# A change to a kernel

A Trainium2 kernel in raw Bass. Each change is traced through the code before it is run; then its result is given, and at the end why.

## The inputs

From the reference program:

~~~python
kernel_name = 'mk_vit_tower_cls_d1_tok_img1024_r4_9eadd8'
~~~

The reference program's inputs, by name, type and shape:

~~~text
x: float32 [8, 256, 256, 1]
cls_tok: float32 [1, 1, 256]
L0_tok_Wa: float32 [1024, 1]
L0_tok_ba: float32 [1]
L0_tok_Wd1: float32 [3072, 3]
L0_tok_bd1: float32 [3]
L0_tok_Wd2: float32 [12288, 3]
L0_tok_bd2: float32 [3]
L0_tok_Wd3: float32 [49152, 3]
L0_tok_bd3: float32 [3]
L0_attn_W_qkv: float32 [4, 256, 3072]
L0_attn_W_r: float32 [4, 256, 1024]
L0_attn_W_o: float32 [4, 1024, 256]
L0_attn_u: float32 [16, 64]
L0_attn_v: float32 [16, 64]
L0_attn_ln1_g: float32 [4, 256]
L0_attn_ln1_b: float32 [4, 256]
L0_attn_W_ff1: float32 [4, 256, 1024]
L0_attn_b_ff1: float32 [4, 1024]
L0_attn_W_ff2: float32 [4, 1024, 256]
L0_attn_b_ff2: float32 [4, 256]
L0_attn_ln2_g: float32 [4, 256]
L0_attn_ln2_b: float32 [4, 256]
L0_ffn_macro_w: float32 [256, 4]
L0_ffn_micro_w: float32 [4, 256, 2]
L0_ffn_gate_w: float32 [8, 256, 512]
L0_ffn_up_w: float32 [8, 256, 512]
L0_ffn_down_w: float32 [8, 512, 256]
~~~

## The kernel

This version passes the check below. Parts that the changes do not touch are left out, as marked.

~~~python
from contextlib import ExitStack
import numpy as np
import concourse.bass as bass
from concourse import mybir
F32 = mybir.dt.float32
F16 = mybir.dt.float16
I32 = mybir.dt.int32
ALU = mybir.AluOpType
ACT = mybir.ActivationFunctionType
AX = mybir.AxisListType
P = 128
B = 8
IMG = 256
D = IMG
KC = D // P
S = IMG + 1
CLS = IMG
L, H, DH, DF = 4, 16, 64, 1024
HD = H * DH
NP = HD // P
QT = 2
FC = DF // P
EPS = 1e-5
WS = 16.0
NT = B * QT + 1
E_N, E_F, E_G, E_K = 8, 512, 4, 2
# ... lines 27 to 30 left out
C_QKV, C_R, C_1, C_O, C_2 = 0, 6144, 8192, 10240, 12288
# ... lines 32 to 34 left out
G1, B1, G2, B2, BF2, BF1 = 0, 2, 4, 6, 8, 10
PAR_COLS = 18
BF1W = PAR_COLS
PAR_ALL = BF1W + FC
# ... lines 39 to 63 left out
def token_stage(nc, io, keep):
    NS = 3
    with ExitStack() as ctx:
# ... lines 67 to 74 left out
        bias = sb("gate_bias", [P, 10])
        scale = sb("gate_scale", [P, 10])
# ... lines 77 to 100 left out
        bank = [ctx.enter_context(nc.psum_tensor(f"ta{i}", [P, 512], F32)) for i in range(8)]
        ident, W, u16, wm, rT2, kr16, sel, res_w, par_all, par, cc = (keep[k] for k in (
            "ident", "w", "u16", "wm", "rT2", "kr16", "sel", "res_w", "par_all", "par", "cc"))
# ... lines 104 to 121 left out
        def _(sp):
# ... lines 123 to 126 left out
            sp.dma_start(bias[:, :], io["gate_bias"].partition_broadcast(P)).then_inc(wd_in, 16)
            sp.dma_start(ident[:, :], io["c_ident"]).then_inc(small_in, 16)
            sp.dma_start(cls_row[:, :], io["cls_tok"].partition_broadcast(B)).then_inc(small_in, 16)
            for dst, src in ((uv[:, :, :], io["uv"]), (hmask[:, :, :], io["c_hmask"]), (r_f[:, :, :], io["c_rT"]),
                             (sel[:, :, :], io["c_sel"]), (par_all[:, :, 0:PAR_COLS], io["par"]),
# ... lines 132 to 148 left out
        def _(pool):
# ... lines 150 to 155 left out
            for a, b_, v in ((0, 1, -0.125), (1, 4, 0.125), (4, 7, 0.25), (7, 10, 0.5)):
                pool.memset(scale[:, a:b_], v).then_inc(const_ok, 1)
# ... lines 158 to 160 left out
            step(pool.tensor_scalar(u16[:, :], uv[:, 0, :], WS, None, ALU.mult))
            step(pool.tensor_tensor(uv[:, 1, :], uv[:, 1, :], uv[:, 0, :], ALU.subtract))
            step(pool.tensor_scalar(uv[:, 1, :], uv[:, 1, :], WS, None, ALU.mult))
            step(pool.tensor_tensor(wm[:, :, :], hmask[:, :, :], uv[:, 1, :].unsqueeze(2).broadcast_to([P, NP, 32]), ALU.mult))
            step(pool.tensor_scalar(rT2[:, 0, :, :], r_f[:, :, :], 1.0, None, ALU.mult))
            step(pool.tensor_tensor(rT2[:, 1, :, :], r_f[:, :, :], rT2[:, 0, :, :], ALU.subtract))
            step(pool.tensor_scalar(res_w[:, 0, :], ident[:, :], WS, -WS / D, ALU.mult, ALU.add))
            step(pool.memset(res_w[:, 1, :], -WS / D))
            for i in range(BY_POOL):
                t, c = wst[:, i % NS, :], slice(i * 2048, (i + 1) * 2048)
                pool.wait_ge(w_hi, i + 1)
                pool.tensor_tensor(W[:, 1, c], t, W[:, 0, c], ALU.subtract).then_inc(w_lo, 1)
        @block.scalar
        def _(act):
# ... lines 175 to 181 left out
            def weights_hi(i):
# ... lines 183 to 186 left out
                if i < BY_POOL:
                    act.activation(t, t, ACT.Copy, scale=WS).then_inc(w_scaled, 1)
                    act.wait_ge(w_scaled, i + 1)
                    act.activation(hi, t, ACT.Copy).then_inc(w_hi, 1)
                else:
                    act.activation(hi, t, ACT.Copy, scale=WS).then_inc(w_hi, 1)
# ... lines 193 to 213 left out
            act.activation(rstd[:, 1, :], rstd[:, 0, :], ACT.Exp, scale=-0.5).then_inc(y0_ok, 1)
# ... lines 215 to 222 left out
        def _(v):
# ... lines 224 to 235 left out
            def split_weights(i):
# ... lines 237 to 240 left out
                v.scalar_tensor_tensor(W[:, 1, c], wst[:, i % NS, :], WS, W[:, 0, c],
                                       ALU.mult, ALU.subtract).then_inc(w_lo_v, 1)
            v.wait_ge(img_in, 16)
            src = img[:, :, :, :]
            for lv in range(3):
# ... lines 246 to 248 left out
                step(v.tensor_tensor(hi, src[:, :, :, 0:2 * c:2], src[:, :, :, 1:2 * c:2], ALU.subtract))
                d = det[lv][:, :, :, :].rearrange("p b k (r c) -> p b k r c", c=c)
                for out, x, op in ((app[lv][:, :, :, :], lo, ALU.add), (d[:, :, 0], lo, ALU.subtract),
                                   (d[:, :, 1], hi, ALU.add), (d[:, :, 2], hi, ALU.subtract)):
# ... lines 253 to 270 left out
            step(v.tensor_tensor(z[:, :, :], bank[0][:, 0:B * 10].rearrange("p (b m) -> p b m", m=10), bc(scale[:, :], 10), ALU.mult))
            step(v.tensor_scalar(bias[:, 0:1], bias[:, 0:1], -1.0, None, ALU.mult))
            step(v.tensor_tensor(z[:, :, :], z[:, :, :], bc(bias[:, :], 10), ALU.add))
            z3 = z[:, :, 1:10].rearrange("p b (l k) -> p b l k", k=3)
            step(v.tensor_reduce(top[:, :, :], z3, AX.X, ALU.max))
            v.tensor_tensor(z3, z3, top[:, :, :].unsqueeze(3).broadcast_to([P, B, 3, 3]), ALU.subtract).then_inc(logit_ok, 1)
# ... lines 277 to 295 left out
            for lv in (2, 1, 0):
# ... lines 297 to 300 left out
                for out, x, y in ((lo, a, d[:, :, 0]), (hi, d[:, :, 1], d[:, :, 2])):
                    step(v.tensor_tensor(out[:, :, 0:r:2, :], x, y, ALU.add), False)
                    step(v.tensor_tensor(out[:, :, 1:r:2, :], x, y, ALU.subtract), False)
# ... lines 304 to 306 left out
                step(v.tensor_tensor(dst[:, :, :, 1:2 * c:2], lo, hi, ALU.subtract))
# ... lines 308 to 313 left out
            step(v.tensor_scalar(par_all[:, :, BF1W:BF1W + FC], par_all[:, :, BF1:BF1 + FC], WS, None, ALU.mult))
            step(v.tensor_copy(par[:, :], par_all[:, 0, :]))
# ... lines 316 to 320 left out
            for b in range(B + 1):
# ... lines 322 to 327 left out
                v.tensor_tensor(dst, src, hi, ALU.subtract).then_inc(lo_ok, 1)
# ... lines 329 to 332 left out
        def _(pe):
# ... lines 334 to 338 left out
            for j in range(NP):
                if j >= 2:
                    pe.wait_ge(kr_ok, j - 1)
                for i, (k, a, m) in enumerate((k, a, m) for k in range(KC) for a, m in ((0, 0), (0, 1), (1, 0))):
                    c = C_R + k * HD + j * P
# ... lines 344 to 367 left out
def layer_norm_rows(v, step, x, out, stats, mv, rstd, var_ok, y0_ok):
# ... lines 369 to 381 left out
    for t in range(NT):
        step(v.tensor_scalar(out[0:rows(t), t, :], x[0:rows(t), t, :], mv[0:rows(t), t, 0:1], rstd[0:rows(t), 1, t:t + 1],
                             ALU.subtract, ALU.mult), t == NT - 1)
# ... lines 385 to 402 left out
VBD_COPY = H * HD + H * DH
VBD_IMAGE = 3 * VBD_COPY
def vbd_rows(vbd, b, j):
    return vbd[b, :].rearrange("(c n) -> c n", c=3)[:, 4 * j * HD:4 * (j + 1) * HD].rearrange("c (i n) -> c i n", i=4)
def vbd_diagonal(vbd, copy):
    first = copy * VBD_COPY
    return vbd[:, first:first + H * (HD + DH)].rearrange("b (h n) -> b h n", h=H)[:, :, 0:DH]
class Kind:
    def __init__(self, first, last, last_layer, opening, final):
        self.first, self.last, self.last_layer = first, last, last_layer
        self.ln2 = not opening
        self.next = not final
# ... lines 415 to 417 left out
MIDDLE = Kind(False, False, False, False, False)
# ... lines 419 to 427 left out
ORDER = tuple(range(C_R // SPLIT, C_1 // SPLIT)) + tuple(range(C_R // SPLIT)) + tuple(range(C_1 // SPLIT, PLAIN))
def kind_of(g):
# ... lines 430 to 434 left out
    return CLOSING if b == B - 1 else MIDDLE
def chunk_plan(b, kind):
    if kind.first:
        return (("we", None, E_CHUNKS, False),)
    if kind is MIDDLE:
        return (("w", PLAIN + (b - 1) * 2, 2, True), ("w", (b - 1) * 6, 6, False))
    if kind is CLOSING:
        return (("w", PLAIN + 12, 2, True), ("w", 36, 4, False), ("w", PLAIN + 14, 2, True))
    if kind is TAIL:
        return (("we", L * E_CHUNKS + (b - 1) * 8, 8, False),)
    return ()
# ... lines 446 to 449 left out
def attention_stage(nc, io, keep):
    with ExitStack() as ctx:
        sb = lambda n, s, d=F32: ctx.enter_context(nc.sbuf_tensor(n, s, d))
        sem = lambda n: ctx.enter_context(nc.semaphore(n))
        W, ident, hcls, u16, wm, rT2, kr16, sel, res_w, par_all, par, cc = (keep[k] for k in (
            "w", "ident", "hcls", "u16", "wm", "rT2", "kr16", "sel", "res_w", "par_all", "par", "cc"))
# ... lines 456 to 466 left out
        vs = sb("vs", [P, 2, QT, HD], F16)
        vbd = sb("vbd", [P, HD], F16)
# ... lines 469 to 479 left out
        hid = pt[:, 0:4, :, :, :].rearrange("p h t k s -> p (h t k s)").rearrange("p (t f s) -> p t f s", t=2, f=FC)
# ... lines 481 to 484 left out
        vcl = o2[0:B, :, :, :].rearrange("b t c s -> b (t c s)")[:, 0:2 * HD].rearrange("b (t n) -> b t n", t=2)
        x = sb("x", [P, KC, S])
        sq = sb("sq", [P, KC, S])
        y = sb("y", [P, S])
        t1 = sb("t1", [P, S])
        rel = sb("rel", [P, 2, S])
# ... lines 491 to 494 left out
        bank = [ctx.enter_context(nc.psum_tensor(f"bk{i}", [P, 512], F32)) for i in range(8)]
# ... lines 496 to 501 left out
        w_sem = {n: sem(n) for n in ("w_qk_in", "w_v_in", "w_r_in", "w_o_in", "w_1_in", "w_2_in")}
        vcls_done, kr_done, cc_done, proj_done, v_done = map(sem, ("vcls_done", "kr_done", "cc_done", "proj_done", "v_done"))
# ... lines 504 to 506 left out
        vcls_hi, kr_ok, q_ok, v_hi, ecol_ok = map(sem, ("vcls_hi", "kr_ok", "q_ok", "v_hi", "ecol_ok"))
        e_ok, ec_ok, p_hi, pc_hi, key_hi, rb_ok, o_hi = map(sem, ("e_ok", "ec_ok", "p_hi", "pc_hi", "key_hi", "rb_ok", "o_hi"))
        sq1_ok, ln1_ok, y1_ok, z1_hi, relu_ok, ff1_hi = map(sem, ("sq1_ok", "ln1_ok", "y1_ok", "z1_hi", "relu_ok", "ff1_hi"))
        sq2_ok, ln2_ok, y2_ok, z2_hi = map(sem, ("sq2_ok", "ln2_ok", "y2_ok", "z2_hi"))
        cc_ok, vcls_lo, k_ok, v_lo = map(sem, ("cc_ok", "vcls_lo", "k_ok", "v_lo"))
        qbd_ok, sc_ok, s_ok, p_lo, pc_lo, rs_ok, key_lo, on_ok, o_lo = map(sem, (
            "qbd_ok", "sc_ok", "s_ok", "p_lo", "pc_lo", "rs_ok", "key_lo", "on_ok", "o_lo"))
        par_ok, x1_ok, sum1_ok, newton1, z1_ok, z1_lo, rel_ok, ff1_lo = map(sem, (
            "par_ok", "x1_ok", "sum1_ok", "newton1", "z1_ok", "z1_lo", "rel_ok", "ff1_lo"))
        x2_ok, sum2_ok, vy_ok, sum_ok, mean_ok = map(sem, ("x2_ok", "sum2_ok", "vy_ok", "chunk_sum_ok", "chunk_mean_ok"))
        proj_hi, proj_lo, newton2, scaled2, z2_ok, z2_lo, hcls_ok = map(sem, (
            "proj_hi", "proj_lo", "newton2", "scaled2", "z2_ok", "z2_lo", "hcls_ok"))
        split_in = [sem("split_in0"), sem("split_in1")]
        split_out = [sem("split_out0"), sem("split_out1")]
        scaled, split_hi, split_lo = map(sem, ("scaled", "split_hi", "split_lo"))
        CONST = 6
        SCORE = 1.0 / (DH ** 0.5 * WS * WS)
        block = ctx.enter_context(nc.Block())
        TERMS = ((0, 0), (0, 1), (1, 0))
        OB = (7, 0, 2)
        RB = (1, 6)
        VB = (6, 7, 0, 1)
        FB = (2, 6, 7)
        wcol = lambda t, base, k, n, m: W[:, t, base + k * n + m * P:base + k * n + (m + 1) * P]
        chunk_at = lambda s: s // 2 + NP * (s % 2)
        def slots(h, kind):
# ... lines 533 to 542 stand in the diff
            sp.dma_start(flat(hin), io["hd"][0]).then_inc(hin_in, 16)
            sp.dma_start(lo_row[:, :], io["c_lo_row"]).then_inc(lo_row_in, 16)
            sp.wait_ge(const_ok, CONST)
            for b in range(B):
                sp.dma_start(io["vbd"][b, :].rearrange("(p n) -> p n", p=3 * (H + 1)), vbd[0:3 * (H + 1), :]).then_inc(zero_out, 16)
            sp.wait_ge(zero_out, 16 * B)
            count = sp.alloc_register("sp_count")
            def hold(signal, n):
                if not isinstance(n, int):
                    sp.reg_mov(count, n)
                    n = count
                sp.wait_ge(const_ok, CONST)
                sp.wait_ge(signal, n)
            def store_vcls(atl):
                hold(vcls_lo, atl(2, 2))
                for copy, t in enumerate((0, 0, 1)):
                    sp.dma_start(vbd_diagonal(io["vbd"], copy), vcl[:, t, :].rearrange("b (h d) -> b h d", h=H)).then_inc(vbd_out, 16)
                hold(vbd_out, atl(48, 48))
            def stack(at, part):
                hold(proj_lo, at(16, 8 * part + 8))
                if not isinstance(at.g, int) or at.g:
                    hold(s_done, at(32, 16 * part - 16))
                c0 = NP // 2 * part
                for a in range(2):
                    rows = slice(64 * a, 64 * a + 64)
                    for dst, src, lo in ((qs, rq, (0, 1)), (kh, rk, (0, 0)), (kl, rk, (1, 1))):
                        for half in range(2):
                            sp.dma_start(dst[64 * half:64 * half + 64, 2 * c0 + a:2 * c0 + NP:2, :],
                                         src[rows, lo[half], c0:c0 + NP // 2, :]).then_inc(stack_in, 16)
            def chunk_list(l, b, kind):
                out = []
                for name, base, n, _ in chunk_plan(b, kind):
                    for i in range(n):
                        if name == "we":
                            j = (l * E_CHUNKS if base is None else base) + i
                            out.append((io["we"][j], io["we_split"][j]))
                        else:
                            j = base + i if base + i >= PLAIN else ORDER[base + i]
                            out.append((io["w"][l + 1, j], io["w_split"][l + 1, :, :, bass.ds(j * SPLIT, SPLIT)]))
                return out
            def load_w(name, a, b, layer):
                sp.dma_start(W[:, :, a:b], io["w_split"][layer, :, :, a:b]).then_inc(w_sem[name], 16)
            def load_vbd(g):
                hold(o_done, 8 * g)
                for j in range(4):
# ... lines 588 to 593 stand in the diff
                sp.dma_start(flat(hres), io["hd"][g % B]).then_inc(hres_in, 16)
            def body(at, l, b, kind):
                n0 = chunks_before(at, l, kind)
                at1 = At(sp, at.g + 1)
                plan = chunk_list(l, b, kind)
                after = kind_of(at.g + 1) if kind.next else None
                def load_chunk(c):
                    hold(split_lo, n0 * 2 + (c - 1) if c >= 2 else n0 * 2)
                    sp.dma_start(wf[:, c % 2, :], plan[c][0]).then_inc(split_in[c % 2], 16)
                def store_chunk(c):
                    hold(split_lo, n0 * 2 + (c + 1))
                    sp.dma_start(plan[c][1], wh[:, c % 2, :, :]).then_inc(split_out[c % 2], 16)
                    if c + 2 < len(plan):
                        load_chunk(c + 2)
                if kind is CLOSING:
                    for k in range(KC):
                        c = C_QKV + k * 3 * HD + 2 * HD
                        load_w("w_v_in", c, c + HD, l + 1)
                for c in range(2 if plan else 0):
                    load_chunk(c)
                if kind.entry:
                    load_w("w_o_in", C_O, C_2, l)
                    load_w("w_1_in", C_1, C_O, l)
                    hold(ff2_done, at(2, 0))
                    load_w("w_2_in", C_2, W_COLS, l)
                if kind is MIDDLE and b == B - 2:
                    for i in range(2):
                        hold(split_out[i], n0 * 16)
                    load_w("w_r_in", C_R, C_1, l + 1)
                if kind.next and not kind.closing:
                    stack(at1, 0)
                if kind.ln2:
                    store(at, (B if kind.entry else b) - 1)
                if kind.closing:
                    stack(at1, 0)
# ... lines 629 to 636 stand in the diff
                        load_w("w_qk_in", c, c + 2 * HD, l + 1)
                late = max(len(plan) - 3, 0)
                for c in range(late):
                    store_chunk(c)
                if kind.next:
                    if not after.entry:
# ... lines 643 to 648 stand in the diff
                    load_hres(at.g + 1)
                if kind is CLOSING or (kind is MIDDLE and b == B - 2):
                    for i in range(2):
                        hold(split_out[i], (n0 + len(plan) // 2) * 16)
            def store(at, b):
                hold(z2_lo, at(2, 0))
                hold(hd_out, at(16, -16))
                sp.dma_start(io["hd"][b], flat(hout)).then_inc(hd_out, 16)
            store_vcls(At(sp, 0))
            for part in range(2):
                stack(At(sp, 0), part)
            load_vbd(0)
            load_hres(0)
            load_hin(0)
            iterations(sp, body)
            store(At(sp, L * B), B - 1)
            sp.wait_ge(hd_out, 16 * L * B)
# ... lines 666 to 668 left out
        def _(pool):
# ... lines 670 to 676 left out
            def split_projection(at, s):
                j = chunk_at(s)
                dst = rq if j < NP else rk
                n = at.put(count, 8, s // 2 + 1)
                pool.wait_ge(const_ok, CONST)
                pool.wait_ge(q_ok if j < NP else k_ok, n)
                pool.tensor_scalar(dst[:, 0, j % NP, :], rel[:, s % 2, :], 1.0, 1.0, ALU.mult, ALU.mult).then_inc(proj_hi, 1)
                pool.wait_ge(proj_hi, at(16, s + 1))
                pool.tensor_tensor(dst[:, 1, j % NP, :], rel[:, s % 2, :], dst[:, 0, j % NP, :], ALU.subtract).then_inc(proj_lo, 1)
# ... lines 686 to 694 left out
            def ln2_normalise(at):
                for k in range(KC):
                    pool.wait_ge(newton2, at(3, 0))
                    pool.tensor_tensor(x[:, k, :], x[:, k, :], y[:, :], ALU.mult).then_inc(scaled2, 1)
            def ln2_gain(at):
                for k in range(KC):
                    n = at.put(count, 2, k - 1)
                    pool.wait_ge(const_ok, CONST)
                    pool.wait_ge(scaled2, n)
                    pool.tensor_scalar(x[:, k, :], x[:, k, :], par[:, G2 + k:G2 + k + 1], par[:, B2 + k:B2 + k + 1],
                                       ALU.mult, ALU.add).then_inc(z2_ok, 1)
            def ln2_lo(at, b):
                for k in range(KC):
                    pool.wait_ge(z2_hi, at(2, k - 1))
                    pool.tensor_tensor(hout[:, 1, k, :], x[:, k, :], hout[:, 0, k, :], ALU.subtract).then_inc(z2_lo, 1)
                n = at.put(count, 2, 0)
# ... lines 711 to 721 stand in the diff
                            centred_before += 1
                            m = at.put(count2, 2, centred_before - 2)
                        pool.wait_ge(const_ok, CONST)
                        pool.wait_ge(split_in[i], count)
                        if centred:
                            pool.wait_ge(mean_ok, m)
                            pool.tensor_scalar(wf[:, i, :], wf[:, i, :], WS, row_mean[:, i:i + 1], ALU.mult, ALU.add).then_inc(scaled, 1)
                        else:
                            pool.tensor_scalar(wf[:, i, :], wf[:, i, :], WS, 1.0, ALU.mult, ALU.mult).then_inc(scaled, 1)
                        pool.reg_mov(count, n0 * 2 + (c + 1))
                        pool.reg_mov(count2, n0 * 16 + 16 * (c // 2))
                        pool.wait_ge(const_ok, CONST)
                        pool.wait_ge(scaled, count)
                        pool.wait_ge(split_out[i], count2)
                        pool.tensor_scalar(wh[:, i, 0, :], wf[:, i, :], 1.0, 1.0, ALU.mult, ALU.mult).then_inc(split_hi, 1)
                        pool.wait_ge(split_hi, n0 * 2 + (c + 1))
                        pool.tensor_tensor(wh[:, i, 1, :], wf[:, i, :], wh[:, i, 0, :], ALU.subtract).then_inc(split_lo, 1)
                        c += 1
            for s in range(2 * NP):
                split_projection(At(pool, 0), s)
            def body(at, l, b, kind):
                at1 = At(pool, at.g + 1)
                for h in range(H):
                    for s in slots(h, kind):
                        split_projection(at1, s)
                    if h == 3 and kind.ln2:
                        ln2_newton(at)
                    if h == 4 and kind.ln2:
                        ln2_normalise(at)
                    if h == 5 and kind.ln2:
# ... lines 752 to 759 stand in the diff
            ln2_gain(At(pool, L * B))
            ln2_lo(At(pool, L * B), B - 1)
        @block.tensor
        def _(pe):
            mm = pe.matmul
            count = pe.alloc_register("pe_count")
            def project(at, s):
                if s >= 2 or not isinstance(at.g, int) or at.g:
                    pe.wait_ge(q_ok if s % 2 == 0 else k_ok, at(8, s // 2))
                for i, (k, (a, m)) in enumerate((k, t) for k in range(KC) for t in TERMS):
                    r = mm(bank[4 + s % 2][:, 0:S], wcol(a, C_QKV, k, 3 * HD, chunk_at(s)), hin[:, m, k, :], start=i == 0, stop=i == 5)
                r.then_inc(proj_done, 1)
            def project_r(atl, j):
                if j >= 2:
                    pe.wait_ge(kr_ok, atl(8, j - 1))
                for i, (k, (a, m)) in enumerate((k, t) for k in range(KC) for t in TERMS):
                    r = mm(bank[4 + j % 2][:, 0:S], wcol(a, C_R, k, HD, j), rT2[:, m, k, :], start=i == 0, stop=i == 5)
                r.then_inc(kr_done, 1)
            def project_v(at, u):
                tt, half = divmod(u, 2)
                c0 = C_QKV + 2 * HD + half * 512
                for i, (k, (a, m)) in enumerate((k, t) for k in range(KC) for t in TERMS):
                    r = mm(bank[VB[u]][:, :], hin[:, m, k, tt * P:(tt + 1) * P],
                           W[:, a, c0 + k * 3 * HD:c0 + k * 3 * HD + 512], start=i == 0, stop=i == 5)
                r.then_inc(v_done, 1)
            def class_v():
                for half in range(2):
                    c0 = C_QKV + 2 * HD + half * 512
                    for i, (k, (a, m)) in enumerate((k, t) for k in range(KC) for t in TERMS):
                        r = mm(bank[6 + half][0:B, :], hcls[:, m, k, :], W[:, a, c0 + k * 3 * HD:c0 + k * 3 * HD + 512],
# ... lines 790 to 822 left out
            for s in range(2 * NP):
                project(first, s)
# ... lines 825 to 827 left out
            def body(at, l, b, kind):
                at1 = At(pe, at.g + 1)
# ... lines 830 to 840 left out
                for h in range(H):
# ... lines 842 to 854 left out
                    if 0 in slots(h, kind):
                        pe.wait_ge(hin_in, at(16, 32))
                        if kind.closing:
                            pe.wait_ge(kr_ok, atl(8, 8))
                            pe.wait_ge(w_sem["w_qk_in"], atl1(32, 0))
                    for s in slots(h, kind):
                        project(at1, s)
# ... lines 862 to 911 left out
                if kind.entry:
                    pe.wait_ge(w_sem["w_o_in"], atl(16, 0))
                for m_ in range(KC):
                    for i, k in ((i, k) for i in range(2) for k in range(KC)):
                        mm(bank[4 + m_][:, 0:S], res_w[:, int(k != m_), :], hres[:, i, k, :], start=i + k == 0, stop=False)
                    for c in range(NP):
                        if m_ == 0:
                            pe.wait_ge(o_lo, at(8, c + 1))
                        for i, (a, m) in enumerate(TERMS):
                            r = mm(bank[4 + m_][:, 0:S], wcol(a, C_O, c, D, m_), o2[:, m, c, :], start=False, stop=(c == NP - 1 and i == 2))
                    r.then_inc(wo_done, 1)
                if kind.closing:
                    pe.wait_ge(w_sem["w_v_in"], atl1(32, 0))
                if kind.next:
                    project_v(at1, 0)
                variance(sum1_ok, at(1, 1), 3, var1_done)
# ... lines 928 to 933 stand in the diff
                for j in range(FC):
                    if kind.next and 1 <= j <= 2:
                        pe.wait_ge(v_lo, at1(4, j))
                    if j >= 3:
                        pe.wait_ge(ff1_hi, at(8, j - 2))
                        if j % 2:
                            pe.wait_ge(rel_ok, at(4, (j - 3) // 2 + 1))
                    for i, (k, (a, m)) in enumerate((k, t) for k in range(KC) for t in TERMS):
                        r = mm(bank[FB[j % 3]][:, 0:S], wcol(a, C_1, k, DF, j), hmid[:, m, k, :], start=i == 0, stop=i == 5)
# ... lines 943 to 948 stand in the diff
                            pe.wait_ge(ff1_lo, at(8, c + 1))
                        for i, (a, m) in enumerate(TERMS):
                            r = mm(bank[4 + m_][:, 0:S], wcol(a, C_2, c, D, m_), hid[:, m, c, :], start=c + i == 0, stop=(c == FC - 1 and i == 2))
                    r.then_inc(ff2_done, 1)
            iterations(pe, body)
            variance(sum2_ok, L * B, 7, var2_done)
        @block.scalar
        def _(act):
            def take_q(at, s):
                act.wait_ge(proj_done, at(16, s + 1))
                if s or not isinstance(at.g, int) or at.g:
                    act.wait_ge(proj_lo, at(16, s - 1))
                j = chunk_at(s)
                act.activation(rel[:, s % 2, :], bank[4 + s % 2][:, 0:S], ACT.Identity, bias=u16[:, j:j + 1]).then_inc(q_ok, 1)
            def v_part(at, u):
                act.wait_ge(v_done, at(4, u + 1))
# ... lines 965 to 970 left out
            def first_rstd(var_done, n, bk, log_ok, y_ok):
                act.wait_ge(var_done, n)
                act.activation(y[:, :], bank[bk][:, 0:S], ACT.Ln, bias=eps[:, 0:1]).then_inc(log_ok, 1)
                act.wait_ge(log_ok, n)
                act.activation(y[:, :], y[:, :], ACT.Exp, scale=-0.5).then_inc(y_ok, 1)
# ... lines 976 to 994 left out
            for s in range(0, 2 * NP, 2):
                take_q(first, s)
# ... lines 997 to 1004 left out
            def body(at, l, b, kind):
                at1, atl, atl1 = At(act, at.g + 1), At(act, l), At(act, l + 1)
                act.wait_ge(sc_ok, at(1, 1))
                act.activation(ec[:, :], ec[:, :], ACT.Exp, bias=nbc[:, 0:1], scale=-1.0, accum_out=sumc[:, 0:1]).then_inc(ec_ok, 1)
                for h in range(H):
                    for qt in range(QT):
                        act.wait_ge(s_ok, at(32, 2 * h + qt + 1))
                        act.activation(E[:, h % 2, qt, :], E[:, h % 2, qt, :], ACT.Exp, bias=nb[:, 2 * h + qt:2 * h + qt + 1],
                                       scale=-1.0, accum_out=sums[:, qt, h:h + 1]).then_inc(e_ok, 1)
                    for s in slots(h, kind):
                        if s % 2 == 0:
                            take_q(at1, s)
# ... lines 1017 to 1037 left out
                for c in range(NP):
                    act.wait_ge(rb_done, at(8, c + 1))
                    if c >= 2:
                        act.wait_ge(on_ok, at(8, c - 1))
                    act.activation(sq[:, c % 2, :], bank[RB[c % 2]][:, 0:S], ACT.Copy, scale=1.0 / WS).then_inc(rb_ok, 1)
                    if c:
                        o_part(at, c - 1)
                o_part(at, NP - 1)
                for m in range(KC):
                    act.wait_ge(wo_done, at(2, m + 1))
                    act.activation(sq[:, m, :], bank[4 + m][:, 0:S], ACT.Square, scale=1.0 / WS).then_inc(sq1_ok, 1)
                if kind.next:
                    v_part(at1, 0)
                first_rstd(var1_done, at(1, 1), 3, ln1_ok, y1_ok)
                if kind.next:
                    v_part(at1, 1)
                for k in range(KC):
# ... lines 1055 to 1070 stand in the diff
            iterations(act, body)
            first_rstd(var2_done, L * B, 7, ln2_ok, y2_ok)
            ln2_hi(At(act, L * B))
        @block.vector
        def _(v):
            count = v.alloc_register("dve_count")
            def take_k(at, s):
                j = chunk_at(s)
                v.wait_ge(proj_done, at(16, s + 1))
                v.wait_ge(proj_lo, at(16, s - 1))
                v.tensor_tensor(rel[:, s % 2, :], bank[4 + s % 2][:, 0:S], kr16[:, j - NP, :], ALU.add).then_inc(k_ok, 1)
            def v_part(at, u):
                v.wait_ge(v_hi, at(4, u + 1))
                tt, half = divmod(u, 2)
                c = slice(half * 512, half * 512 + 512)
                v.tensor_tensor(vs[:, 1, tt, c], bank[VB[u]][:, :], vs[:, 0, tt, c], ALU.subtract).then_inc(v_lo, 1)
            def class_v(atl):
                for half in range(2):
                    v.wait_ge(vcls_hi, atl(2, half + 1))
                    c = slice(half * 512, half * 512 + 512)
                    v.tensor_tensor(vcl[:, 1, c], bank[6 + half][0:B, :], vcl[:, 0, c], ALU.subtract).then_inc(vcls_lo, 1)
            def class_q(at):
                v.wait_ge(proj_lo, at(16, 16))
# ... lines 1094 to 1105 left out
            def sum_squares(ready, n, done):
                v.wait_ge(ready, n)
                v.tensor_tensor(t1[:, :], sq[:, 0, :], sq[:, 1, :], ALU.add).then_inc(done, 1)
# ... lines 1109 to 1114 left out
            for s in range(1, 2 * NP, 2):
                take_k(first, s)
# ... lines 1117 to 1119 left out
            def p_part(at, h):
                v.wait_ge(p_hi, at(16, h + 1))
                v.tensor_tensor(pt[:, h, 1, :, 0:IMG], bank[2 + h % 2][:, :].rearrange("p (k s) -> p k s", k=QT),
                                pt[:, h, 0, :, 0:IMG], ALU.subtract).then_inc(p_lo, 1)
# ... lines 1124 to 1126 left out
            def o_part(at, c):
                v.wait_ge(o_hi, at(8, c + 1))
                v.tensor_tensor(o2[:, 1, c, :], x[:, c % 2, :], o2[:, 0, c, :], ALU.subtract).then_inc(o_lo, 1)
            def chunk_mean(at, l, kind, c, k):
# ... lines 1131 to 1135 left out
                v.tensor_scalar(row_mean[:, i:i + 1], row_mean[:, i:i + 1], -WS / SPLIT, None, ALU.mult).then_inc(mean_ok, 1)
            def body(at, l, b, kind):
                at1, atl, atl1 = At(v, at.g + 1), At(v, l), At(v, l + 1)
# ... lines 1139 to 1144 left out
                for h in range(H):
# ... lines 1146 to 1156 left out
                    for s in slots(h, kind):
                        if s % 2:
                            take_k(at1, s)
# ... lines 1160 to 1163 left out
                    if h == 3:
                        v.wait_ge(pc_hi, at(1, 1))
                        v.tensor_tensor(by_quad(pt[:, :, 1, :, CLS]), class_rows(bank[6][:, 0:QT * P].rearrange("p (k w) -> p k w", k=QT)),
                                        by_quad(pt[:, :, 0, :, CLS]), ALU.subtract).then_inc(pc_lo, 1)
# ... lines 1168 to 1189 left out
                if kind is MIDDLE or kind is CLOSING:
                    chunk_mean(at, l, kind, 0, 0)
                    chunk_mean(at, l, kind, 1, 1)
                for c in range(NP):
# ... lines 1194 to 1197 left out
                    v.tensor_tensor(x[:, c % 2, :], bank[OB[c % 3]][:, 0:S], sq[:, c % 2, :], ALU.mult).then_inc(on_ok, 1)
# ... lines 1199 to 1201 left out
                if kind.entry:
                    v.wait_ge(z2_lo, at(2, 0))
                    v.tensor_copy(par[:, :], par_all[:, l, :]).then_inc(par_ok, 1)
                    v.wait_ge(par_ok, atl(1, 0))
                v.wait_ge(o_lo, at(8, 8))
                for m in range(KC):
                    if m == KC - 1:
                        sum_squares(sq1_ok, at(2, 2), sum1_ok)
                    v.wait_ge(sq1_ok, at(2, m + 1))
                    v.tensor_scalar(x[:, m, :], bank[4 + m][:, 0:S], 1.0 / WS, None, ALU.mult).then_inc(x1_ok, 1)
                if kind.next:
                    v_part(at1, 0)
                variance_y(y1_ok, at(1, 1), 3, newton1)
                v.wait_ge(newton1, at(3, 1))
                v.scalar_tensor_tensor(t1[:, :], t1[:, :], -0.5, y[:, :], ALU.mult, ALU.mult).then_inc(newton1, 1)
                v.wait_ge(newton1, at(3, 2))
                v.scalar_tensor_tensor(y[:, :], t1[:, :], 1.5, y[:, :], ALU.add, ALU.mult).then_inc(newton1, 1)
                v.wait_ge(newton1, at(3, 3))
                v.wait_ge(x1_ok, at(2, 2))
                for k in range(KC):
                    v.scalar_tensor_tensor(x[:, k, :], x[:, k, :], par[:, G1 + k:G1 + k + 1], y[:, :], ALU.mult, ALU.mult).then_inc(z1_ok, 1)
                for k in range(KC):
                    v.wait_ge(z1_hi, at(2, k + 1))
                    v.scalar_tensor_tensor(hmid[:, 1, k, :], x[:, k, :], par[:, B1 + k:B1 + k + 1], hmid[:, 0, k, :],
# ... lines 1226 to 1231 stand in the diff
                def hidden_lo(j):
# ... lines 1233 to 1247 stand in the diff
                hidden_lo(FC - 1)
                if kind.next:
                    v_part(at1, 2)
                    v_part(at1, 3)
                    class_q(at1)
                v.wait_ge(z1_lo, at(2, 2))
                for m in range(KC):
                    if m == KC - 1:
                        sum_squares(sq2_ok, at(2, 2), sum2_ok)
                    v.wait_ge(sq2_ok, at(2, m + 1))
                    v.tensor_scalar(x[:, m, :], bank[4 + m][:, 0:S], 1.0 / WS, par[:, BF2 + m:BF2 + m + 1], ALU.mult, ALU.add).then_inc(x2_ok, 1)
            iterations(v, body)
            variance_y(y2_ok, L * B, 7, vy_ok)
def expert_stage(nc, io, keep):
    with ExitStack() as ctx:
        sb = lambda n, s, d=F32: ctx.enter_context(nc.sbuf_tensor(n, s, d))
        sem = lambda n: ctx.enter_context(nc.semaphore(n))
# ... lines 1265 to 1307 left out
        hid = sb("hidden", [P, E_K, 2, E_F], F16)
        bank = [ctx.enter_context(nc.psum_tensor(f"ex{i}", [P, 512], F32)) for i in range(8)]
# ... lines 1310 to 1339 left out
        def _(sp):
# ... lines 1341 to 1352 left out
            def hold(signal, n):
                if not isinstance(n, int):
                    sp.reg_mov(count, n)
                    n = count
                sp.wait_ge(zero_ok, ZEROS)
                sp.wait_ge(signal, n)
            def load(j, parity):
                sp.dma_start(xs[:, parity, :], io["xs"][bass.ds(j * P, P), :]).then_inc(xs_in[parity], 16)
            def tile(at, parity, last):
                if not isinstance(at.g, int):
                    hold(x_done, at(1, 1))
                    hold(h_ok[1], at(1, 1))
                    load(at(1, 2), parity)
                hold(y_ok, at(1, 1))
# ... lines 1367 to 1378 left out
        def _(pool):
# ... lines 1380 to 1396 left out
        def _(act):
# ... lines 1398 to 1401 left out
            act.activation(rstd[:, 1, :], rstd[:, 0, :], ACT.Exp, scale=-0.5).then_inc(y0_ok, 1)
# ... lines 1403 to 1409 left out
            act.activation(s_[:, 0:NT - 1, :], bank[1][:, 0:(NT - 1) * n].rearrange("p (t n) -> p t n", n=n), ACT.Exp, scale=-1.0 / WS).then_inc(rexp_ok, 1)
            act.activation(s_[0:B, NT - 1, :], bank[1][0:B, (NT - 1) * n:NT * n], ACT.Exp, scale=-1.0 / WS).then_inc(rexp_ok, 1)
# ... lines 1412 to 1415 left out
            def silu(at, k):
                act.wait_ge(gu_done[k], at(1, 1))
                act.wait_ge(h_ok[k], at(1, 0))
                act.activation(gs[:, k, :], bank[2 * k][:, :], ACT.Silu, scale=1.0 / WS).then_inc(silu_ok[k], 1)
            def hidden_hi(at, k):
                act.wait_ge(t_done[k], at(1, 1))
                act.activation(hid[:, k, 0, :], bank[4 + k][:, :], ACT.Copy).then_inc(hid_hi[k], 1)
# ... lines 1423 to 1435 left out
        def _(v):
# ... lines 1437 to 1444 left out
            step(v.tensor_scalar(rw[:, :, :], rw[:, :, :], WS, None, ALU.mult))
            step(v.tensor_copy(rw2[:, 0, :, :], rw[:, :, :]))
            step(v.tensor_tensor(rw2[:, 1, :, :], rw[:, :, :], rw2[:, 0, :, :], ALU.subtract))
# ... lines 1448 to 1461 left out
            for b in range(B + 1):
                v.wait_ge(xt_hi, b + 1)
                src, dst = images(b)
                v.tensor_tensor(dst(1), src, dst(0), ALU.subtract).then_inc(xt_lo, 1)
# ... lines 1466 to 1472 left out
            for i in range(E_G):
                step(v.tensor_tensor(eq[:, :, i:i + 1], eq[:, :, i:i + 1], rem[:, :, :], ALU.mult))
                step(v.tensor_tensor(rem[:, :, :], rem[:, :, :], eq[:, :, i:i + 1], ALU.subtract))
# ... lines 1476 to 1494 left out
            step(v.tensor_tensor(base[:, :], end[:, :], tiles_n[:, :], ALU.subtract))
            step(v.tensor_scalar(base[:, :], base[:, :], float(P), None, ALU.mult))
            step(v.tensor_tensor(place[:, :, :], tg(2), upto_n, ALU.add))
            step(v.tensor_tensor(place[:, :, :], place[:, :, :], total[:, :, :], ALU.subtract))
# ... lines 1499 to 1520 left out
            def rows_lo(at, parity):
                v.wait_ge(x_hi, at(1, 1))
                v.tensor_tensor(xt[:, parity, 1, :, :].rearrange("p k s -> p (k s)"), bank[7][:, 0:D],
                                xt[:, parity, 0, :, :].rearrange("p k s -> p (k s)"), ALU.subtract).then_inc(x_lo, 1)
# ... lines 1525 to 1529 left out
            def hidden_lo(at, k):
                v.wait_ge(hid_hi[k], at(1, 1))
                v.tensor_tensor(hid[:, k, 1, :], bank[4 + k][:, :], hid[:, k, 0, :], ALU.subtract).then_inc(hid_lo[k], 1)
            def tile(at, parity, last):
# ... lines 1534 to 1546 left out
                v.tensor_scalar(ys[:, parity, :], bank[6][:, 0:D], 1.0 / (WS * WS), None, ALU.mult).then_inc(y_ok, 1)
# ... lines 1548 to 1556 left out
        def _(pe):
# ... lines 1558 to 1615 left out
            def down(at, k, g):
# ... lines 1617 to 1619 left out
                for i, (f, (a, m)) in enumerate((f, t) for f in range(EFC) for t in TERMS):
                    w = we[:, bass.ds(g * E_K + k, 1), DOWN + f, a, :].rearrange("p e c -> p (e c)")
                    r = mm(bank[6][:, 0:D], hid[:, k, m, f * P:(f + 1) * P], w, start=k + i == 0, stop=(k == E_K - 1 and i == EFC * 3 - 1))
                if k == E_K - 1:
                    r.then_inc(down_done, 1)
            def tile(at, parity, last):
# ... lines 1626 to 1629 left out
                if not last:
                    at1 = At(pe, at.g + 1)
                    gate_up(at1, 1 - parity, 0, pe.snap(of_tile[1 - parity], min_val=0, max_val=E_G - 1))
# ... lines 1633 to 1649 left out
def clear(nc, semaphores):
    with nc.Block() as block:
        @block.gpsimd
        def _(pool):
            for s in semaphores:
                pool.sem_clear(s)
def vit_tower(nc, io):
# ... lines 1657 to 1660 left out
    io["cc"] = nc.dram_tensor("cc_dram", [H * S], F32, kind="Internal").ap()
# ... lines 1662 to 1666 left out
    with ExitStack() as ctx:
        sb = lambda n, s, d=F32: ctx.enter_context(nc.sbuf_tensor(n, s, d))
        keep = {"ident": sb("ident", [P, P])}
        with ExitStack() as inner:
            keep["w"] = inner.enter_context(nc.sbuf_tensor("w_sb", [P, 2, W_COLS], F16))
# ... lines 1672 to 1681 left out
            held("par", [P, PAR_ALL])
# ... lines 1683 to 1685 left out
def laid_out(i):
# ... lines 1687 to 1692 left out
    a = {
# ... lines 1694 to 1700 left out
        "par": np.concatenate([by_col(g("L0_attn_" + n)) for n in ("ln1_g", "ln1_b", "ln2_g", "ln2_b", "b_ff2", "b_ff1")], axis=2).transpose(1, 0, 2),
        "b2": g("L0_attn_b_ff2").reshape(-1),
        "uv": np.stack([g("L0_attn_" + n).reshape(NP, P).T for n in ("u", "v")], axis=1),
# ... lines 1704 to 1718 left out
~~~

## The check

Each version is built for the chip and then run in the instruction-level simulator with its race detector on. The run must end, and the outputs must be finite and agree with the reference within bounds. A version can fail by a data race, a semaphore race, a deadlock, NaN or inf, wrong values, a read of memory that it has not written, or a refusal by the build. The simulator fills memory that was never written with NaN and refuses most reads of bytes that still belong to an earlier tile.

## Change 1, to the kernel above

~~~diff
--- before.py
+++ after.py
@@ -533,10 +533,11 @@
             if not kind.next:
                 return ()
             if not kind.closing:
-                return (h,)
-            return tuple(i - NP for i in range((3 * h + 1) // 2, (3 * h + 4) // 2) if i >= NP)
+                return (h,) if h < LATE[0] else ()
+            return tuple(i - NP for i in range((3 * h + 1) // 2, (3 * h + 4) // 2) if NP <= i < NP + LATE[0])
         def position_slots(h, kind):
             return tuple(i for i in range((3 * h + 1) // 2, (3 * h + 4) // 2) if i < NP) if kind.closing else ()
+        LATE = (2 * NP - 2, 2 * NP - 1)
         flat = lambda t: t[:, :, :, :].rearrange("p t k s -> p (t k s)")
         @block.sync
         def _(sp):
@@ -588,6 +589,7 @@
                     sp.dma_start(vbd[32 * j:32 * j + 12, :], vbd_rows(io["vbd"], g % B, j)).then_inc(vbd_in, 16)
             def load_hin(g):
                 hold(v_done, 4 * g + 4)
+                hold(proj_done, 16 * g + 16)
                 sp.dma_start(flat(hin), io["hd"][(g + 1) % B]).then_inc(hin_in, 16)
             def load_hres(g):
                 hold(ff1_done, 8 * g)
@@ -629,8 +631,6 @@
                 if kind.entry:
                     store_vcls(At(sp, l))
                     load_vbd(at.g)
-                if kind.next:
-                    stack(at1, 1)
                 if kind is MIDDLE and b == B - 2:
                     for k in range(KC):
                         c = C_QKV + k * 3 * HD
@@ -643,6 +643,7 @@
                         load_vbd(at.g + 1)
                     if after.next:
                         load_hin(at.g + 1)
+                    stack(at1, 1)
                 for c in range(late, len(plan)):
                     store_chunk(c)
                 if kind.next:
@@ -711,11 +712,14 @@
                 pool.wait_ge(const_ok, CONST)
                 pool.wait_ge(z2_lo, n)
                 pool.tensor_copy(hcls[:, :, :, b], hout[:, :, :, CLS]).then_inc(hcls_ok, 1)
-            def split_chunks(at, l, b, kind):
+            def split_chunks(at, l, b, kind, late_splits):
                 n0 = chunks_before(at, l, kind)
                 c = centred_before = 0
+                late = max(sum(n for _, _, n, _ in chunk_plan(b, kind)) - 3, 0)
                 for _, _, n, centred in chunk_plan(b, kind):
                     for _ in range(n):
+                        if c == late:
+                            late_splits()
                         i = c % 2
                         pool.reg_mov(count, n0 * 16 + 16 * (c // 2 + 1))
                         if centred:
@@ -752,8 +756,12 @@
                         ln2_gain(at)
                     if h == 9 and kind.ln2:
                         ln2_lo(at, (B if kind.entry else b) - 1)
-                if chunk_plan(b, kind):
-                    split_chunks(at, l, b, kind)
+                if kind.next:
+                    late_splits = lambda: [split_projection(at1, s) for s in LATE]
+                    if chunk_plan(b, kind):
+                        split_chunks(at, l, b, kind, late_splits)
+                    else:
+                        late_splits()
             iterations(pool, body)
             ln2_newton(At(pool, L * B))
             ln2_normalise(At(pool, L * B))
@@ -928,6 +936,10 @@
                 if kind.next:
                     for u in range(1, 4):
                         project_v(at1, u)
+                    pe.wait_ge(sq1_ok, at(2, 2))
+                    pe.wait_ge(x1_ok, at(2, 2))
+                    for s in LATE:
+                        project(at1, s)
                 pe.wait_ge(z1_lo, at(2, 2))
                 if kind.entry:
                     pe.wait_ge(w_sem["w_1_in"], atl(16, 0))
@@ -943,6 +955,9 @@
                     r.then_inc(ff1_done, 1)
                 if kind.entry:
                     pe.wait_ge(w_sem["w_2_in"], atl(16, 0))
+                if kind.next:
+                    pe.wait_ge(q_ok, at1(8, 8))
+                    pe.wait_ge(k_ok, at1(8, 8))
                 for m_ in range(KC):
                     for c in range(FC):
                         if m_ == 0:
@@ -1055,16 +1070,17 @@
                     act.wait_ge(z1_ok, at(2, k + 1))
                     act.activation(hmid[:, 0, k, :], x[:, k, :], ACT.Identity, bias=par[:, B1 + k:B1 + k + 1]).then_inc(z1_hi, 1)
                 if kind.next:
-                    act.wait_ge(proj_lo, at1(16, 16))
+                    take_q(at1, LATE[0])
                 for j in range(FC):
                     act.wait_ge(ff1_done, at(8, j + 1))
                     if j % 2:
                         act.wait_ge(ff1_lo, at(8, j - 1))
-                        act.activation(rel[:, 1, :], bank[FB[j % 3]][:, 0:S], ACT.Relu, bias=par[:, BF1 + j:BF1 + j + 1], scale=1.0 / WS).then_inc(relu_ok, 1)
+                        act.activation(sq[:, 1, :], bank[FB[j % 3]][:, 0:S], ACT.Relu, bias=par[:, BF1 + j:BF1 + j + 1], scale=1.0 / WS).then_inc(relu_ok, 1)
                     act.activation(hid[:, 0, j, :], bank[FB[j % 3]][:, 0:S], ACT.Relu, bias=par[:, BF1 + j:BF1 + j + 1], scale=1.0 / WS).then_inc(ff1_hi, 1)
                 if kind.next:
                     v_part(at1, 2)
                     v_part(at1, 3)
+                act.wait_ge(ff1_lo, at(8, 8))
                 for m in range(KC):
                     act.wait_ge(ff2_done, at(2, m + 1))
                     act.activation(sq[:, m, :], bank[4 + m][:, 0:S], ACT.Square, bias=par[:, BF2 + m:BF2 + m + 1], scale=1.0 / WS).then_inc(sq2_ok, 1)
@@ -1226,6 +1242,7 @@
                                            ALU.add, ALU.subtract).then_inc(z1_lo, 1)
                 if kind.next:
                     v_part(at1, 1)
+                    take_k(at1, LATE[1])
                 if kind is CLOSING:
                     chunk_mean(at, l, kind, 6, 2)
                     chunk_mean(at, l, kind, 7, 3)
@@ -1233,15 +1250,15 @@
                     v.wait_ge(ff1_hi, at(8, j + 1))
                     if j % 2:
                         v.wait_ge(relu_ok, at(4, j // 2 + 1))
-                        v.tensor_tensor(hid[:, 1, j, :], rel[:, 1, :], hid[:, 0, j, :], ALU.subtract).then_inc(ff1_lo, 1)
+                        v.tensor_tensor(hid[:, 1, j, :], sq[:, 1, :], hid[:, 0, j, :], ALU.subtract).then_inc(ff1_lo, 1)
                     else:
                         v.wait_ge(rel_ok, at(4, j // 2 + 1))
-                        v.scalar_tensor_tensor(hid[:, 1, j, :], rel[:, 0, :], 1.0 / WS, hid[:, 0, j, :],
+                        v.scalar_tensor_tensor(hid[:, 1, j, :], sq[:, 0, :], 1.0 / WS, hid[:, 0, j, :],
                                                ALU.mult, ALU.subtract).then_inc(ff1_lo, 1)
                 for j in range(0, FC, 2):
                     v.wait_ge(ff1_hi, at(8, j + 1))
                     v.wait_ge(ff1_lo, at(8, max(j - 1, 0)))
-                    v.tensor_scalar(rel[:, 0, :], bank[FB[j % 3]][:, 0:S], par[:, BF1W + j:BF1W + j + 1], 0.0, ALU.add, ALU.max).then_inc(rel_ok, 1)
+                    v.tensor_scalar(sq[:, 0, :], bank[FB[j % 3]][:, 0:S], par[:, BF1W + j:BF1W + j + 1], 0.0, ALU.add, ALU.max).then_inc(rel_ok, 1)
                     if j:
                         hidden_lo(j - 1)
                     hidden_lo(j)
~~~

### Trace

1. The hunks, in order.
- `slots`: now 14 slots (0..13) in both forms; `LATE = (14, 15)`.
- `load_hin`: adds `hold(proj_done, 16*g+16)` before `hin` is overwritten.
- SP body: removes `stack(at1, 1)` ahead of the `w_qk_in` load of `W`, and puts it back after `load_hin`.
- Pool `split_chunks`: runs the splits of slots 14 and 15 (`rq`/`rk`, `rel`, `proj_hi`, `proj_lo`) before chunk `late`.
- PE: `project(at1, 14)` and `project(at1, 15)` into banks 4 and 5 after `project_v`; new waits on `q_ok`/`k_ok` before the second feed-forward product.
- ACT: `take_q(at1, 14)`; ReLU scratch moves from `rel[:,1]` to `sq[:,1]`; new `ff1_lo` wait.
- DVE: `take_k(at1, 15)`; scratch moves from `rel[:,0]` to `sq[:,0]`.

2. Do the slots still cover 0..15 once each? Non-closing bodies give h = 0..13, one slot each. For a closing body, h=5 gives range(8, 9), so slot 0; h=6 gives range(9, 11), slots 1 and 2; the filter `NP <= i < NP + 14` stops at i=21, slot 13. Adding 14 and 15 makes the set complete. `chunk_at(14)` = 7 and `chunk_at(15)` = 7 + 8 = 15, legal columns of the QK part of `W`.

3. Banks 4 and 5. Slot 14 writes `bank[4]`, which held the output projection. Its readers are ACT Square (`sq1_ok`) and DVE (`x1_ok`), and PE waits for both at `at(2, 2)`. Afterwards the second feed-forward product writes the same banks. Could it meet `take_q` or `take_k`? `pe.wait_ge(q_ok, at1(8, 8))` and the matching `k_ok` wait close that. The first feed-forward product uses banks 2, 6, 7, apart from 4 and 5.

4. `rel`. `take_q` for 14 writes `rel[:,0]` after `proj_lo >= at1(16, 13)`, so slot 12's reader is done. `take_k` for 15 waits for 14 splits, so slot 13's is done. The next body's slot 0 waits for `at1(16, -1)` in its own numbering, which is slot 14 split. No overlap.

5. `sq` as scratch. ACT's first `sq[:,1]` ReLU (j=1) follows `ff1_done`, which follows `z1_lo`, which follows the DVE sum of `sq` in queue and data order. Later odd ReLUs wait for `ff1_lo >= at(8, j-1)`: for j=3 that is 2, so `hidden_lo(1)` has read. DVE's `sq[:,0]` write for j=2 waits for `ff1_lo` 1, so `hidden_lo(0)` has read. The final Squares overwrite both halves after `ff1_lo >= at(8, 8)`. These close.

6. Can the new order deadlock? MIDDLE has 8 chunks, so `late` = 5. SP stores chunks 0..4, loading up to 6, then holds on `proj_done` and `proj_lo` for slots 14 and 15. Pool splits chunks 0..4, then does the late splits before chunk 5. Those need `take_q` and `take_k`, which need PE's late products, which need `sq1_ok`, `x1_ok` and earlier slots. None of these needs chunk 5 stored. In CLOSING, `chunk_mean` of chunk 7 needs `load_chunk(7)`, issued in `store_chunk(5)` after `stack(at1, 1)`; `take_k(at1, 15)` stands before that mean on DVE and `take_q` before the ReLUs on ACT. Chunk 5 is not centred. No cycle shows.

7. `hin`. Late products read it after `project_v`. `load_hin(at.g + 1)` holds `proj_done >= 16*(g+1) + 16`, all sixteen of at1. Closed by the added hold.

8. The removed `stack(at1, 1)`: which waits went with it? Its first line is `hold(proj_lo, at1(16, 16))`: all sixteen projections of the next image had been computed and split. In the old order the statement right after it was, for `kind is MIDDLE and b == B - 2`, the loop over k with `load_w("w_qk_in", c, c + 2 * HD, l + 1)`. That DMA writes `W[:, :, c:c + 2048]`, the whole Q and K part for both k, with the next layer's weights.

9. Who reads those columns at b = 6? Body b=6 projects image 7 of the same layer l. Next-layer weights are awaited only in the closing body, by `pe.wait_ge(w_sem["w_qk_in"], atl1(32, 0))`. So slots 14 and 15 of body 6 read `wcol(a, C_QKV, k, 3 * HD, 7)` and `wcol(a, C_QKV, k, 3 * HD, 15)`, which must still be layer l.

10. What does SP wait for before this load now? In body 6: `load_chunk(0)` and `load_chunk(1)` with `split_lo >= n0 * 2`, and the `split_out` holds at `n0 * 16` before `w_r_in` (all earlier chunks); `stack(at1, 0)` with `proj_lo >= at1(16, 8)` and `s_done >= at1(32, -16)`; `store` with `z2_lo >= at(2, 0)` and `hd_out`. `kind.entry` work does not apply at b=6. `s_done` at half the heads and `z2_lo`, made by Pool at h=9, order at best slots up to about 9. Slots 14 and 15 are issued after the attention output projection and `project_v(at1, 3)`. The new `proj_done` hold stands in `load_hin`, after the load and after `store_chunk(0..4)`. Could an `io["w_split"]` dependency delay the load? No `hold` stands between `store` and it in the printed code.

11. Does PE hold back anything? `project` waits for `q_ok` or `k_ok` and nothing about `W`; the DMA waits for nothing about PE's late products. The DMA write of `W` and the matmul reads are therefore unordered. SP reaches the load around the tenth head, so the DMA normally lands before the late products, which would also give image 7 mixed-layer Q and K. The Trainium skill says DMA engines do not wait on semaphores: any semaphore wait happens on the issuing sequencer before dispatch, and none there covers this pair.

12. Is any fault met earlier? Bodies 0..5 of layer 0 do not issue this load, and steps 2 to 7 found nothing there. The chunk-plan length of the `first` kind rests on an unprinted `E_CHUNKS`, but `late = max(n - 3, 0)` is always reached. `sq` shapes are the same [P, S] as `rel`, and F32, so no operand rule changes.

13. Forecast: in layer 0, body b=6, the `w_qk_in` DMA should be reported against PE's reads of the QK weights, since moving `stack(at1, 1)` removed the only wait for all sixteen projections. Wrong values would be the consequence if the detector stayed silent; the race is met first.

Verdict before the run: it fails with a data race (chance of passing: 4 in 100).

### Result

The version failed with a data race.

~~~text
RaceCondition: Single-core race (core 0)
WRITE(w_sb) without proper synchronization with prior op READ(w_sb) which is PE instruction #3655, but this WRITE is only synchronized with PE instructions through #3645. The current op is SDMA packets on HWDGE queue of SP (qSPDynamicHW) engines 0,1,2,3,4,5,6,7,8,9,10,11,12,13,14,15 (#376 on engine 0).
Prior Instruction I-15114 :  PE Matmult out=[dt.float32@bk4_set:[[512, 128], [1, 257]]] in=[dt.float16@hin_set+514:[[1028, 128], [1, 257]], dt.float16@w_sb_set+640:[[28672, 128], [1, 128]]] start_tensor_calc=False stop_tensor_calc=False tile_size=(128, 128) tile_position=(0, 0) 
Current Instruction I-1441 :  SP DMACopy out=[dt.float16@w_sb_set:[[28672, 128], [14336, 2], [1, 2048]]] in=[dt.float16@w_split_dram_set+3670016:[[14336, 256], [1, 1], [1, 2048]]] queue=qSPDynamicHW mode=Copy oob_is_err=True cce_op=AluOpType.bypass single_packet=False ant_dge_precooked=False  update:S[w_qk_in]+=16
~~~

## Trying a fix

Steps 8 to 11 found it. Source offset 3670016 = 256 * 14336 selects layer 1; the DMA starts at column 0. PE #3655 reads column 640, chunk 5, into `bk4`: slot 10, sooner than the named slots 14 and 15. SP must await all sixteen products before this load.

~~~diff
--- before.py
+++ after.py
@@ -633,4 +633,5 @@
                     load_vbd(at.g)
                 if kind is MIDDLE and b == B - 2:
+                    hold(proj_done, at1(16, 16))
                     for k in range(KC):
                         c = C_QKV + k * 3 * HD
~~~

`proj_done` rises on the last matmul of each slot, so `at1(16, 16)` puts every layer-l read of Q and K columns before both DMAs. The new risk is a deadlock, as SP now waits before `store_chunk(0)`. Late products need `sq1_ok` and `x1_ok`; the DVE means before them need only chunks 0 and 1, already loaded. Pool's late splits are not awaited there. Another race hidden by this one, in left-out lines, remains possible. Chance of passing: 83 in 100.

The patched version passed the check.

The pass confirms that the new hold orders the load behind all sixteen products and that SP's wait there causes no deadlock; the patched version was not run on a chip. The patch cures the fault and keeps every hunk of the change. In body 6, `store_chunk(0)` to `store_chunk(4)`, queued behind the hold on SP, now start after slot 15's product; before the change they stood behind the wait in `stack(at1, 1)`. No other printed load needs the same mend.

## Why change 1 failed

The deciding rule, from the Trainium skill's DMA page, is that a DMA is ordered after earlier work by semaphores that its issuing engine awaits. Before the change, the `hold(proj_lo, at1(16, 16))` inside `stack(at1, 1)` did that for this load. Afterwards the furthest wait was `z2_lo`, which Pool makes at `h == 9` after splitting slot 9, so slots 10 to 15 stayed open.

A chip would be exposed too: those slots could multiply by the next layer's weights (not run).

The trace in hindsight. The forecast was right. Steps 8 to 11 decided it: the wait that left with `stack(at1, 1)`, the `W` columns it guarded, and the holds that remained.

Step 10 itself found that the holds order slots only "up to about 9", which the run bears out. Steps 9 and 11 then followed only slots 14 and 15, the "late products", though slots 10 to 13 are open as well. This narrows the pair and leaves the cause intact.

Step 11's "normally lands before the late products" is a timing guess that no run shows. The patched version keeps the new use of banks 4 and 5, the `sq` scratch and the late splits, and passes, so under the simulator nothing contradicts steps 3 to 7 on them.

To carry over. When a call that contains a wait is moved later on an issuing queue, list every DMA it used to precede, and find for each the last access to the bytes it overwrites, the last write of the bytes it reads, and remaining waits that cover both. Here `stack(at1, 1)` looked like a copy but also guarded the weight reload.
